# First full version of the fused two-layer SAGE-pool and three-layer GIN kernel: setup, segment-end search, five edge passes, dense phases and hand-written semaphores

A Trainium2 kernel in raw Bass, reviewed for correctness before it was run.

## The reference

~~~python
import numpy as np
import jax
import jax.numpy as jnp
def _softmax(x, axis=-1):
    return jax.nn.softmax(x, axis=axis)
def _gelu(x):
    return jax.nn.gelu(x, approximate=True)
def _silu(x):
    return jax.nn.silu(x)
def _sigmoid(x):
    return jax.nn.sigmoid(x)
def _layernorm(x, axis=-1, eps=1e-05):
    m = jnp.mean(x, axis=axis, keepdims=True)
    v = jnp.var(x, axis=axis, keepdims=True)
    return (x - m) / jnp.sqrt(v + eps)
def _scatter_add(tgt, idx, src, axis=0):
    return tgt.at[idx].add(src)
def _segment_sum(src, seg, n):
    return jax.ops.segment_sum(src, seg, n)
kernel_name = 'mk_gnn_preln_d2_gnn_r8_886263'
def setup_inputs(seed: int=0):
    np.random.seed(seed)
    _w = jnp.asarray
    def _rec_inputs():
        import jax
        import jax.numpy as jnp
        _gk = jax.random.key(seed)
        x = -0.000202 + 1 * jax.random.normal(jax.random.fold_in(_gk, 1), (12500, 64), jnp.float32)
        _s = jax.random.randint(jax.random.fold_in(_gk, 2), (200000,), 0, 12500, jnp.int32)
        _d = jax.random.randint(jax.random.fold_in(_gk, 3), (200000,), 0, 12500, jnp.int32)
        _loop = jnp.arange(12500, dtype=jnp.int32)
        src = jnp.concatenate([_s, _d, _loop])
        dst = jnp.concatenate([_d, _s, _loop])
        _o = jnp.argsort(dst, stable=True)
        src = src[_o]
        dst = dst[_o]
        edge_weight1 = jax.random.uniform(jax.random.fold_in(_gk, 13), (412500, 1), jnp.float32, 0.0, 0.999999)
        return (x, src, dst, edge_weight1)
    x, src, dst, edge_weight1 = _rec_inputs()
    def _L0_gnn_setup():
        import jax, jax.numpy as jnp
        import numpy as np
        N_NODES = 12500
        def _sage_pool_layer(x, src, dst, W_pool, b_pool, W_self, W_neigh, bias):
            m = jax.nn.relu(x[src] @ W_pool + b_pool)
            agg = jax.ops.segment_max(m, dst, num_segments=N_NODES)
            agg = jnp.where(jnp.isfinite(agg), agg, jnp.zeros((), x.dtype))
            return x @ W_self + agg @ W_neigh + bias
        key = jax.random.key(seed)
        ks = jax.random.split(key, 13)
        d = 64
        E = 200000
        s = 1.0 / np.sqrt(d)
        inp = {'x': jax.random.normal(ks[0], (N_NODES, d), jnp.float32), 'edge_src': jax.random.randint(ks[1], (E,), 0, N_NODES, jnp.int32), 'edge_dst': jax.random.randint(ks[2], (E,), 0, N_NODES, jnp.int32)}
        names = ['W_pool1', 'b_pool1', 'W_self1', 'W_neigh1', 'bias1', 'W_pool2', 'b_pool2', 'W_self2', 'W_neigh2', 'bias2']
        shapes = [(d, d), (d,), (d, d), (d, d), (d,)] * 2
        for name, shp, k in zip(names, shapes, ks[3:]):
            inp[name] = jax.random.uniform(k, shp, jnp.float32, -s, s)
        return inp
    _L0_gnn_all = _L0_gnn_setup()
    _L0_gnn_in = {k: v for k, v in _L0_gnn_all.items() if k in ('W_pool1', 'b_pool1', 'W_self1', 'W_neigh1', 'bias1', 'W_pool2', 'b_pool2', 'W_self2', 'W_neigh2', 'bias2')}
    del _L0_gnn_all
    def _L1_gnn_setup():
        import jax, jax.numpy as jnp
        import numpy as np
        N_NODES = 12500
        N_EDGES = 200000
        HID = 64
        N_LAYERS = 3
        BN_EPS = 1e-05
        key = jax.random.key(seed)
        ks = jax.random.split(key, 10)
        x = jax.random.normal(ks[0], (N_NODES, HID), dtype=jnp.float32)
        edge_index = jax.random.randint(ks[1], (2, N_EDGES), 0, N_NODES, dtype=jnp.int64)
        edge_atten = jax.random.uniform(ks[2], (N_EDGES, 1), dtype=jnp.float32)
        s = 1.0 / np.sqrt(HID)
        W1 = jax.random.normal(ks[3], (N_LAYERS, HID, HID), dtype=jnp.float32) * s
        b1 = jax.random.normal(ks[4], (N_LAYERS, HID), dtype=jnp.float32) * s
        gamma = jnp.ones((N_LAYERS, HID), dtype=jnp.float32)
        beta = jnp.zeros((N_LAYERS, HID), dtype=jnp.float32)
        W2 = jax.random.normal(ks[5], (N_LAYERS, HID, HID), dtype=jnp.float32) * s
        b2 = jax.random.normal(ks[6], (N_LAYERS, HID), dtype=jnp.float32) * s
        return {'x': x, 'edge_index': edge_index, 'edge_atten': edge_atten, 'W1': W1, 'b1': b1, 'gamma': gamma, 'beta': beta, 'W2': W2, 'b2': b2}
    _L1_gnn_all = _L1_gnn_setup()
    _L1_gnn_in = {k: v for k, v in _L1_gnn_all.items() if k in ('W1', 'b1', 'gamma', 'beta', 'W2', 'b2')}
    del _L1_gnn_all
    return {'x': x, 'src': src, 'dst': dst, 'edge_weight1': edge_weight1, 'L0_gnn_W_pool1': _L0_gnn_in['W_pool1'], 'L0_gnn_b_pool1': _L0_gnn_in['b_pool1'], 'L0_gnn_W_self1': _L0_gnn_in['W_self1'], 'L0_gnn_W_neigh1': _L0_gnn_in['W_neigh1'], 'L0_gnn_bias1': _L0_gnn_in['bias1'], 'L0_gnn_W_pool2': _L0_gnn_in['W_pool2'], 'L0_gnn_b_pool2': _L0_gnn_in['b_pool2'], 'L0_gnn_W_self2': _L0_gnn_in['W_self2'], 'L0_gnn_W_neigh2': _L0_gnn_in['W_neigh2'], 'L0_gnn_bias2': _L0_gnn_in['bias2'], 'L1_gnn_W1': _L1_gnn_in['W1'], 'L1_gnn_b1': _L1_gnn_in['b1'], 'L1_gnn_gamma': _L1_gnn_in['gamma'], 'L1_gnn_beta': _L1_gnn_in['beta'], 'L1_gnn_W2': _L1_gnn_in['W2'], 'L1_gnn_b2': _L1_gnn_in['b2']}
def reference(x, src, dst, edge_weight1, L0_gnn_W_pool1, L0_gnn_b_pool1, L0_gnn_W_self1, L0_gnn_W_neigh1, L0_gnn_bias1, L0_gnn_W_pool2, L0_gnn_b_pool2, L0_gnn_W_self2, L0_gnn_W_neigh2, L0_gnn_bias2, L1_gnn_W1, L1_gnn_b1, L1_gnn_gamma, L1_gnn_beta, L1_gnn_W2, L1_gnn_b2):
    import jax
    import jax.numpy as jnp
    def _L0_gnn_ref(x, edge_src, edge_dst, W_pool1, b_pool1, W_self1, W_neigh1, bias1, W_pool2, b_pool2, W_self2, W_neigh2, bias2):
        import jax, jax.numpy as jnp
        import numpy as np
        N_NODES = 12500
        def _sage_pool_layer(x, src, dst, W_pool, b_pool, W_self, W_neigh, bias):
            m = jax.nn.relu(x[src] @ W_pool + b_pool)
            agg = jax.ops.segment_max(m, dst, num_segments=N_NODES)
            agg = jnp.where(jnp.isfinite(agg), agg, jnp.zeros((), x.dtype))
            return x @ W_self + agg @ W_neigh + bias
        h = _sage_pool_layer(x, edge_src, edge_dst, W_pool1, b_pool1, W_self1, W_neigh1, bias1)
        h = jnp.tanh(h)
        h = _sage_pool_layer(h, edge_src, edge_dst, W_pool2, b_pool2, W_self2, W_neigh2, bias2)
        return h
    def _L1_gnn_ref(x, edge_index, edge_atten, W1, b1, gamma, beta, W2, b2):
        import jax, jax.numpy as jnp
        import numpy as np
        N_NODES = 12500
        N_EDGES = 200000
        HID = 64
        N_LAYERS = 3
        BN_EPS = 1e-05
        src = edge_index[0]
        dst = edge_index[1]
        n = x.shape[0]
        for i in range(N_LAYERS):
            msg = x[src] * edge_atten
            agg = jax.ops.segment_sum(msg, dst, num_segments=n)
            h = agg + x
            h = h @ W1[i] + b1[i]
            mu = jnp.mean(h, axis=0)
            var = jnp.var(h, axis=0)
            h = (h - mu) * jax.lax.rsqrt(var + BN_EPS) * gamma[i] + beta[i]
            h = jax.nn.relu(h)
            h = h @ W2[i] + b2[i]
            x = jax.nn.relu(h)
        return x
    edge_index = jnp.stack([src, dst])
    h = jnp.maximum(_layernorm(x, axis=-1), 0.0)
    x = x + _L0_gnn_ref(h, src, dst, L0_gnn_W_pool1, L0_gnn_b_pool1, L0_gnn_W_self1, L0_gnn_W_neigh1, L0_gnn_bias1, L0_gnn_W_pool2, L0_gnn_b_pool2, L0_gnn_W_self2, L0_gnn_W_neigh2, L0_gnn_bias2)
    h = jnp.maximum(_layernorm(x, axis=-1), 0.0)
    x = x + _L1_gnn_ref(h, edge_index, edge_weight1, L1_gnn_W1, L1_gnn_b1, L1_gnn_gamma, L1_gnn_beta, L1_gnn_W2, L1_gnn_b2)
    return x
_drawn_inputs = setup_inputs
def setup_inputs(seed=0):
    import zlib
    import numpy as np
    out = dict(_drawn_inputs(seed))
    spreads = {'L1_gnn_gamma': (1.0, 0.2), 'L1_gnn_beta': (0.0, 0.1)}
    factors = {'L0_gnn_b_pool1': 3.059, 'L1_gnn_b1': 8.0}
    for name, (base, spread) in spreads.items():
        noise = np.random.default_rng([zlib.crc32(name.encode()), seed]).standard_normal(out[name].shape)
        drawn = base * np.exp(spread * noise) if base else spread * noise
        out[name] = jnp.asarray(drawn.astype(out[name].dtype))
    for name, factor in factors.items():
        out[name] = (out[name] * factor).astype(out[name].dtype)
    return out
~~~

## The kernel

A first version; none has passed the check yet.

The kernel runs the whole pre-norm GNN on one core in raw Bass. Sorted edges are laid out 3224 per partition. In five passes the messages are gathered by `src`, folded along each partition with a running max or sum that resets at segment boundaries, and stored as per-edge states. Runs that cross partitions are repaired by a carry scan and a scatter, and each node then gathers its segment-end row, located by a two-level count search over `dst`. Dense layers run on block-diagonal weights over pairs of node tiles, and explicit semaphores let the engines overlap.

~~~python
from contextlib import ExitStack
import numpy as np
import concourse.bass as bass
from concourse import mybir
N, D, E = 12500, 64, 412500
P = 128
NT = -(-N // P)
LAST_ROWS = N - (P - 1) * NT
PAIRS = NT // 2
PER_GROUP = 4
NG = -(-PAIRS // PER_GROUP)
GROUPS = [(PER_GROUP * g, min(PAIRS, PER_GROUP * (g + 1))) for g in range(NG)]
SLOTS, SLOT_STEPS = 4, 13
TURN = SLOTS * SLOT_STEPS
HALF = TURN // 2
TURNS = -(-E // (P * TURN))
STEPS = TURNS * TURN
LAST_STEPS = E - (P - 1) * STEPS
ZERO_ROW = P * STEPS
PASSES = 5
MAX_PASSES = 2
ROW = 625
E_ROWS = E // ROW
HALF_SAMPLES = E_ROWS // 2
SEARCH_SLOTS = 4
LN_EPS = BN_EPS = 1e-5
def build(nc, io):
    F32, I32 = mybir.dt.float32, mybir.dt.int32
    ALU, ACT, AX = mybir.AluOpType, mybir.ActivationFunctionType, mybir.AxisListType
    ctx = ExitStack()
    with ctx:
        def sb(name, shape, dt=F32):
            return ctx.enter_context(nc.sbuf_tensor(name, shape, dt))
        def ps(name):
            return ctx.enter_context(nc.psum_tensor(name, [P, 512], F32))
        def sem(name):
            return ctx.enter_context(nc.semaphore(name))
        table = nc.dram_tensor("table", [P * NT, D], F32, kind="Internal").ap()
        states = nc.dram_tensor("states", [P * STEPS + 1, D], F32, kind="Internal").ap()
        table_rows = table.rearrange("(p t) f -> p (t f)", p=P)
        states_rows = states[0:P * STEPS, :].rearrange("(p j) f -> p (j f)", p=P)
        dst_rows = io["dst"].rearrange("(r c) -> r c", c=ROW)
        x_res = sb("x_res", [P, NT * D])
        node = sb("node", [P, NT * D])
        agg = sb("agg", [P, NT * D])
        feat = sb("feat", [P, PAIRS * P])
        src = sb("src", [P, STEPS], I32)
        same = sb("same", [P, STEPS])
        weight = sb("weight", [P, STEPS])
        dst = sb("dst_sb", [P, STEPS + 1], I32)
        idx_st = sb("idx_st", [P, TURN], I32)
        same_st = sb("same_st", [P, TURN])
        weight_st = sb("weight_st", [P, TURN])
        rows = sb("rows", [P, SLOTS, SLOT_STEPS, D])
        state = sb("state", [P, SLOTS, SLOT_STEPS, D])
        samples = sb("samples", [P, E_ROWS])
        sample_i = agg[0:1, NT * D - E_ROWS:].bitcast(I32)
        sample_f = agg[0:1, NT * D - 2 * E_ROWS:NT * D - E_ROWS]
        nval_i = sb("nval_i", [P, NT + 1], I32)
        nval = sb("nval", [P, NT + 1])
        cnt_rows = sb("cnt_rows", [P, NT + 1])
        row_idx = sb("row_idx", [P, NT + 1], I32)
        cnt_in = sb("cnt_in", [P, NT + 1])
        cnt = sb("cnt", [P, NT + 1])
        some = sb("some", [P, NT])
        ends_f = sb("ends_f", [P, NT])
        ends = sb("ends", [P, NT], I32)
        lead_flags = agg[:, 0:STEPS]
        lead = sb("lead", [P, 1])
        cont = sb("cont", [P, 1])
        whole = sb("whole", [P, 1])
        fix_f = sb("fix_f", [P, 1])
        base_i = sb("base_i", [P, 1], I32)
        fix_row = sb("fix_row", [P, 1], I32)
        whole_t = sb("whole_t", [D, P])
        carry = sb("carry", [D, P + 1])
        fixed_rows = sb("fixed_rows", [P, D])
        search_i = agg[:, 0:SEARCH_SLOTS * ROW].bitcast(I32).rearrange("p (s c) -> p s c", c=ROW)
        search_f = agg[:, SEARCH_SLOTS * ROW:2 * SEARCH_SLOTS * ROW].rearrange("p (s c) -> p s c", c=ROW)
        search_out = rows[:, :, :, :].rearrange("p s j f -> p (s j f)")
        agg_t = sb("agg_t", [P, 2, 512])
        ident = sb("ident", [P, P])
        ones = sb("ones", [1, P])
        stat = sb("stat", [P, 4, NT])
        centred = sb("centred", [P, 512])
        squares = sb("squares", [P, 512])
        bn = sb("bn", [P, PAIRS, 6])
        bn_mv = sb("bn_mv", [P, 2])
        bn_mean = sb("bn_mean", [P, 1])
        bn_dev = sb("bn_dev", [P, 1])
        bn_var = sb("bn_var", [P, 1])
        bn_std = sb("bn_std", [P, 1])
        bn_scale = sb("bn_scale", [P, 1])
        bn_shift = sb("bn_shift", [P, 1])
        fold = sb("fold", [P, P])
        W_NAMES = ["pool1", "self1", "neigh1", "pool2", "self2", "neigh2"] + \
            [f"w1_{i}" for i in range(3)] + [f"w2_{i}" for i in range(3)]
        W_FROM = [io["L0_gnn_W_pool1"], io["L0_gnn_W_self1"], io["L0_gnn_W_neigh1"],
                  io["L0_gnn_W_pool2"], io["L0_gnn_W_self2"], io["L0_gnn_W_neigh2"]] + \
            [io["L1_gnn_W1"][i] for i in range(3)] + [io["L1_gnn_W2"][i] for i in range(3)]
        w_all = sb("w_all", [P, len(W_NAMES), P])
        W = {n: w_all[:, i, :] for i, n in enumerate(W_NAMES)}
        ROWS_FROM = [("pool1", io["L0_gnn_b_pool1"]), ("pool2", io["L0_gnn_b_pool2"]),
                     ("out2", io["L0_gnn_bias2"])] + [(f"b2_{i}", io["L1_gnn_b2"][i]) for i in range(3)]
        bias_rows = sb("bias_rows", [1, len(ROWS_FROM), D])
        B_ROW = {n: bias_rows[:, i:i + 1, :] for i, (n, _) in enumerate(ROWS_FROM)}
        COLS_FROM = [("out1", io["L0_gnn_bias1"])] + [(f"{a}_{i}", io[b][i]) for i in range(3) for a, b in
                     (("b1", "L1_gnn_b1"), ("gamma", "L1_gnn_gamma"), ("beta", "L1_gnn_beta"))]
        cols = sb("cols", [P, len(COLS_FROM)])
        COL = {n: cols[:, i:i + 1] for i, (n, _) in enumerate(COLS_FROM)}
        PARAMS = 16 * (2 * len(W_FROM) + len(ROWS_FROM) + 2 * len(COLS_FROM))
        ps_t = [ps("ps_t0"), ps("ps_t1")]
        ps_f = [ps("ps_f0"), ps("ps_f1")]
        ps_m = [ps("ps_m0"), ps("ps_m1")]
        ps_tail = ps("ps_tail")
        ps_carry = ps("ps_carry")
        zeroed = sem("zeroed")
        x_in = sem("x_in")
        edges_in = sem("edges_in")
        weights_in = sem("weights_in")
        params_in = sem("params_in")
        consts = sem("consts")
        sample_in = sem("sample_in")
        sample_ready = sem("sample_ready")
        own = sem("own")
        same_ready = sem("same_ready")
        lead_ready = sem("lead_ready")
        ln_centred = sem("ln_centred")
        ln_squared = sem("ln_squared")
        ln_var = sem("ln_var")
        ln_root = sem("ln_root")
        ln_ready = sem("ln_ready")
        samples_ps = sem("samples_ps")
        whole_ps = sem("whole_ps")
        row_wanted = sem("row_wanted")
        row_in = [sem(f"row_in{s}") for s in range(SEARCH_SLOTS)]
        row_f = sem("row_f")
        row_counted = sem("row_counted")
        ends_ready = sem("ends_ready")
        table_in = sem("table_in")
        idx_staged = sem("idx_staged")
        same_staged = sem("same_staged")
        weight_staged = sem("weight_staged")
        gathered = [[sem(f"gathered{k}_{s}") for s in range(SLOTS)] for k in range(PASSES)]
        weighted = sem("weighted")
        state_zeroed = sem("state_zeroed")
        step_done = sem("step_done")
        stored = [sem(f"stored{s}") for s in range(SLOTS)]
        tail_t = sem("tail_t")
        carried = sem("carried")
        carry_t = sem("carry_t")
        fix_in = sem("fix_in")
        fixed = sem("fixed")
        fix_out = sem("fix_out")
        agg_in = [sem(f"agg_in{g}") for g in range(NG)]
        summed = sem("summed")
        transposed = sem("transposed")
        copied = sem("copied")
        mixed = sem("mixed")
        activated = sem("activated")
        bn_in = sem("bn_in")
        bn_ps = sem("bn_ps")
        bn_root = sem("bn_root")
        bn_ready = sem("bn_ready")
        normed = sem("normed")
        projected = sem("projected")
        emitted = sem("emitted")
        out_in = sem("out_in")
        IN_PHASES = {"summed": (3, 4, 5), "transposed": range(6), "copied": range(6),
                     "mixed": (1, 3, 4, 5), "activated": (1, 3, 4, 5), "normed": (3, 4, 5),
                     "projected": range(6), "emitted": range(6)}
        def nth(event, phase, g):
            return NG * list(IN_PHASES[event]).index(phase) + g + 1
        def agg_landed(k, g):
            return 16 * 2 * (GROUPS[g][1] - GROUPS[g][0]) * (k + 1)
        def span(g):
            a, b = GROUPS[g]
            return slice(a * P, b * P)
        def by_tile(ap):
            return ap.rearrange("p (t f) -> p t f", f=D)
        block = ctx.enter_context(nc.Block())
        TABLE_DMAS = NG
        @block.sync
        def _(sp):
            x_rows = io["x"][0:(P - 1) * NT, :].rearrange("(p t) f -> p (t f)", t=NT)
            sp.wait_ge(zeroed, 1)
            sp.dma_start(x_res[0:112, :], x_rows[0:112, :]).then_inc(x_in, 16)
            sp.dma_start(x_res[112:P - 1, :], x_rows[112:P - 1, :]).then_inc(x_in, 16)
            sp.dma_start(x_res[P - 1:P, 0:LAST_ROWS * D],
                         io["x"][(P - 1) * NT:N, :].rearrange("(p t) f -> p (t f)", p=1)).then_inc(x_in, 16)
            sp.dma_start(sample_i, io["dst"].rearrange("(r c) -> c r", c=ROW)[ROW - 1:ROW, :],
                         allow_slow_non_contiguous=True).then_inc(sample_in, 16)
            sp.wait_ge(zeroed, 4)
            def load_edges(to, name, at, done):
                full = io[name][0:(P - 1) * STEPS].rearrange("(p j) -> p j", j=STEPS)
                sp.dma_start(to[0:112, at:at + STEPS], full[0:112, :]).then_inc(done, 16)
                sp.dma_start(to[112:P - 1, at:at + STEPS], full[112:P - 1, :]).then_inc(done, 16)
                sp.dma_start(to[P - 1:P, at:at + LAST_STEPS],
                             io[name][(P - 1) * STEPS:E].rearrange("(p j) -> p j", p=1)).then_inc(done, 16)
                return full
            full = load_edges(dst, "dst", 1, edges_in)
            sp.dma_start(dst[1:P, 0:1], full[:, STEPS - 1:STEPS], allow_slow_non_contiguous=True).then_inc(edges_in, 16)
            load_edges(src, "src", 0, edges_in)
            load_edges(weight, "edge_weight1", 0, weights_in)
            sp.dma_start(states[ZERO_ROW:ZERO_ROW + 1, :], carry[0:1, 0:D]).then_inc(weights_in, 16)
            def store_table(phase):
                for g in range(NG):
                    sp.wait_ge(emitted, nth("emitted", phase, g))
                    sp.dma_start(table_rows[:, span(g)], node[:, span(g)]).then_inc(table_in, 16)
            for k in range(PASSES):
                store_table(k)
                def store_turn(turn):
                    for s in range(SLOTS):
                        sp.wait_ge(step_done, turn * TURN + (k * STEPS + (s + 1) * SLOT_STEPS))
                        sp.dma_start(states_rows[:, bass.ds(turn * (TURN * D) + s * SLOT_STEPS * D, SLOT_STEPS * D)],
                                     state[:, s, :, :].rearrange("p j f -> p (j f)")).then_inc(stored[s], 16)
                with sp.Fori(0, TURNS) as turn:
                    store_turn(turn)
            out_rows = io["out"][0:(P - 1) * NT, :].rearrange("(p t) f -> p (t f)", t=NT)
            for g in range(NG):
                sp.wait_ge(emitted, nth("emitted", PASSES, g))
                sp.dma_start(out_rows[0:112, span(g)], node[0:112, span(g)]).then_inc(out_in, 16)
                sp.dma_start(out_rows[112:P - 1, span(g)], node[112:P - 1, span(g)]).then_inc(out_in, 16)
            sp.dma_start(io["out"][(P - 1) * NT:N, :].rearrange("(p t) f -> p (t f)", p=1),
                         node[P - 1:P, 0:LAST_ROWS * D]).then_inc(out_in, 16)
            sp.wait_ge(out_in, 16 * (2 * NG + 1))
        @block.gpsimd
        def _(pool):
            pool.memset(ident[:, :], 0.0).then_inc(consts, 1)
            pool.memset(fold[:, :], 0.0).then_inc(consts, 1)
            pool.iota(nval_i[:, :], pattern=[[1, NT + 1]], base=-1, channel_multiplier=NT).then_inc(consts, 1)
            pool.iota(base_i[:, :], pattern=[[0, 1]], base=0, channel_multiplier=STEPS).then_inc(consts, 1)
            pool.wait_ge(consts, 4)
            pool.affine_select(out=ident[:, :], in_=ident[:, :], compare_op=ALU.not_equal, fill=1.0,
                               base=0, pattern=[[-1, P]], channel_multiplier=1).then_inc(consts, 1)
            for n, off in enumerate((0, D, -D)):
                pool.affine_select(out=fold[:, :], in_=fold[:, :], compare_op=ALU.not_equal, fill=0.5,
                                   base=off, pattern=[[-1, P]], channel_multiplier=1).then_inc(consts, 1)
                pool.wait_ge(consts, 6 + n)
            pool.wait_ge(row_wanted, 1)
            for t in range(NT + 1):
                s = t % SEARCH_SLOTS
                if t >= SEARCH_SLOTS:
                    pool.wait_ge(row_f, t - SEARCH_SLOTS + 1)
                pool.indirect_dma_start(
                    out=search_i[:, s, :], out_offset=None, in_=dst_rows,
                    in_offset=bass.IndirectOffsetOnAxis(ap=row_idx[:, t:t + 1], axis=0)).then_inc(row_in[s], 16)
            for k in range(PASSES):
                pool.wait_ge(table_in, 16 * TABLE_DMAS * (k + 1))
                def gather_turn(turn):
                    for half in range(2):
                        pool.wait_ge(idx_staged, turn * 2 + (k * 2 * TURNS + half + 1))
                        for j in range(half * HALF, (half + 1) * HALF):
                            s, i = divmod(j, SLOT_STEPS)
                            pool.indirect_dma_start(
                                out=rows[:, s, i, :], out_offset=None, in_=table,
                                in_offset=bass.IndirectOffsetOnAxis(ap=idx_st[:, j:j + 1], axis=0),
                            ).then_inc(gathered[k][s], 16)
                with pool.Fori(0, TURNS) as turn:
                    gather_turn(turn)
                for s in range(SLOTS):
                    pool.wait_ge(stored[s], 16 * TURNS * (k + 1))
                if k == 0:
                    pool.wait_ge(ends_ready, 1)
                    pool.wait_ge(weights_in, 64)
                fix_at = bass.IndirectOffsetOnAxis(ap=fix_row[:, :], axis=0)
                pool.indirect_dma_start(out=fixed_rows[:, :], out_offset=None, in_=states,
                                        in_offset=fix_at).then_inc(fix_in, 16)
                pool.wait_ge(fixed, k + 1)
                pool.indirect_dma_start(out=states, out_offset=fix_at, in_=fixed_rows[:, :],
                                        in_offset=None).then_inc(fix_out, 16)
                pool.wait_ge(fix_out, 16 * (k + 1))
                for t in range(NT):
                    pool.indirect_dma_start(
                        out=agg[:, t * D:(t + 1) * D], out_offset=None, in_=states,
                        in_offset=bass.IndirectOffsetOnAxis(ap=ends[:, t:t + 1], axis=0),
                    ).then_inc(agg_in[t // (2 * PER_GROUP)], 16)
        @block.scalar
        def _(sc):
            sc.wait_ge(zeroed, 8)
            for n, w in enumerate(W_FROM):
                sc.dma_start(w_all[0:D, n, 0:D], w).then_inc(params_in, 16)
                sc.dma_start(w_all[D:P, n, D:P], w).then_inc(params_in, 16)
            for n, (_, b) in enumerate(ROWS_FROM):
                sc.dma_start(bias_rows[0:1, n, :], b.rearrange("(a f) -> a f", a=1)).then_inc(params_in, 16)
            for n, (_, b) in enumerate(COLS_FROM):
                for half in range(2):
                    sc.dma_start(cols[half * D:(half + 1) * D, n:n + 1],
                                 b.rearrange("(f a) -> f a", a=1),
                                 allow_slow_non_contiguous=True).then_inc(params_in, 16)
            def copy_transposed(phase, g, to, free):
                sc.wait_ge(transposed, nth("transposed", phase, g))
                if free is not None:
                    sc.wait_ge(*free)
                n = (GROUPS[g][1] - GROUPS[g][0]) * P
                sc.copy(to[:, 0:n], ps_t[g % 2][:, 0:n]).then_inc(copied, 1)
            sc.wait_ge(ln_centred, 1)
            sc.activation(feat[:, :], node[:, :], ACT.Square).then_inc(ln_squared, 1)
            sc.wait_ge(ln_var, 1)
            sc.activation(stat[:, 3, :], stat[:, 2, :], ACT.Sqrt).then_inc(ln_root, 1)
            for g in range(NG):
                copy_transposed(0, g, feat[:, span(g)], None)
            for t in range(NT + 1):
                s = t % SEARCH_SLOTS
                sc.wait_ge(row_in[s], 16 * (t // SEARCH_SLOTS + 1))
                if t >= SEARCH_SLOTS:
                    sc.wait_ge(row_counted, t - SEARCH_SLOTS + 1)
                sc.copy(search_f[:, s, :], search_i[:, s, :]).then_inc(row_f, 1)
            for k in range(PASSES):
                def stage_turn(turn, first):
                    for half in range(2):
                        if not first:
                            sc.wait_ge(step_done, turn * TURN + (k * STEPS + (half + 1) * HALF - TURN))
                        elif k:
                            sc.wait_ge(step_done, k * STEPS)
                        here = slice(half * HALF, (half + 1) * HALF)
                        there = bass.ds(turn * TURN + half * HALF, HALF)
                        sc.copy(idx_st[:, here], src[:, there]).then_inc(idx_staged, 1)
                        sc.copy(same_st[:, here], same[:, there]).then_inc(same_staged, 1)
                        if k >= MAX_PASSES:
                            sc.copy(weight_st[:, here], weight[:, there]).then_inc(weight_staged, 1)
                if k == 0:
                    sc.wait_ge(edges_in, 16 * 7)
                    sc.wait_ge(same_ready, 1)
                if k == MAX_PASSES:
                    sc.wait_ge(weights_in, 64)
                stage_turn(0, True)
                with sc.Fori(1, TURNS) as turn:
                    stage_turn(turn, False)
                phase = k + 1
                if k < MAX_PASSES:
                    for g in range(NG):
                        uses = "mixed" if k == 0 else "projected"
                        free = None
                        if g >= 2:
                            free = (mixed, nth("mixed", phase, g - 2)) if k == 0 else \
                                (projected, nth("projected", phase, g - 2))
                        copy_transposed(phase, g, agg_t[:, g % 2, :], free)
                        if k == 0:
                            if g == 0:
                                sc.wait_ge(params_in, PARAMS)
                            sc.wait_ge(mixed, nth("mixed", phase, g))
                            n = (GROUPS[g][1] - GROUPS[g][0]) * P
                            sc.activation(feat[:, span(g)], ps_f[g % 2][:, 0:n], ACT.Tanh,
                                          bias=COL["out1"]).then_inc(activated, 1)
                        else:
                            sc.wait_ge(ln_var, g + 2)
                            t0, t1 = 2 * GROUPS[g][0], 2 * GROUPS[g][1]
                            sc.activation(stat[:, 3, t0:t1], stat[:, 2, t0:t1], ACT.Sqrt).then_inc(ln_root, 1)
                else:
                    i = k - MAX_PASSES
                    for g in range(NG):
                        copy_transposed(phase, g, agg_t[:, g % 2, :],
                                        (mixed, nth("mixed", phase, g - 2)) if g >= 2 else None)
                        sc.wait_ge(mixed, nth("mixed", phase, g))
                        n = (GROUPS[g][1] - GROUPS[g][0]) * P
                        sc.activation(feat[:, span(g)], ps_f[g % 2][:, 0:n], ACT.Identity,
                                      bias=COL[f"b1_{i}"]).then_inc(activated, 1)
                    sc.wait_ge(bn_in, 3 * i + 3)
                    sc.activation(bn_std[:, :], bn_var[:, :], ACT.Sqrt).then_inc(bn_root, 1)
                    sc.wait_ge(bn_ready, i + 1)
                    for g in range(NG):
                        sc.activation(feat[:, span(g)], feat[:, span(g)], ACT.Relu, bias=bn_shift[:, :],
                                      scale=bn_scale[:, :]).then_inc(normed, 1)
        @block.vector
        def _(v):
            owned = [0]
            def then(instruction):
                owned[0] += 1
                instruction.then_inc(own, 1)
                v.wait_ge(own, owned[0])
            v.memset(x_res[:, LAST_ROWS * D:], 0.0).then_inc(zeroed, 1)
            v.memset(dst[:, 1 + LAST_STEPS:], N).then_inc(zeroed, 1)
            v.memset(src[:, LAST_STEPS:], 0).then_inc(zeroed, 1)
            v.memset(weight[:, LAST_STEPS:], 0.0).then_inc(zeroed, 1)
            v.memset(carry[:, :], 0.0).then_inc(zeroed, 1)
            v.memset(dst[0:1, 0:1], -1).then_inc(zeroed, 1)
            v.memset(ones[:, :], 1.0).then_inc(zeroed, 1)
            v.memset(w_all[:, :, :], 0.0).then_inc(zeroed, 1)
            v.wait_ge(x_in, 48)
            then(v.tensor_reduce(stat[:, 0, :], by_tile(x_res[:, :]), AX.X, ALU.add))
            then(v.tensor_scalar(stat[:, 1, :], stat[:, 0, :], -1.0 / D, None, ALU.mult))
            v.tensor_tensor(by_tile(node[:, :]), by_tile(x_res[:, :]),
                            stat[:, 1, :, None].broadcast_to([P, NT, D]), ALU.add).then_inc(ln_centred, 1)
            v.wait_ge(sample_in, 16)
            v.tensor_copy(sample_f, sample_i).then_inc(sample_ready, 1)
            v.wait_ge(ln_squared, 1)
            then(v.tensor_reduce(stat[:, 0, :], by_tile(feat[:, :]), AX.X, ALU.add))
            v.tensor_scalar(stat[:, 2, :], stat[:, 0, :], 1.0 / D, LN_EPS, ALU.mult, ALU.add).then_inc(ln_var, 1)
            v.wait_ge(ln_root, 1)
            then(v.reciprocal(stat[:, 0, :], stat[:, 3, :]))
            v.scalar_tensor_tensor(by_tile(node[:, :]), by_tile(node[:, :]), 0.0,
                                   stat[:, 0, :, None].broadcast_to([P, NT, D]), ALU.max, ALU.mult).then_inc(ln_ready, 1)
            v.wait_ge(edges_in, 16 * 7)
            v.wait_ge(zeroed, 6)
            v.tensor_tensor(same[:, :], dst[:, 1:STEPS + 1], dst[:, 0:STEPS], ALU.is_equal).then_inc(same_ready, 1)
            v.wait_ge(same_ready, 1)
            def emit_relu(phase, g):
                v.wait_ge(projected, nth("projected", phase, g))
                n = (GROUPS[g][1] - GROUPS[g][0]) * P
                v.tensor_scalar(node[:, span(g)], ps_m[g % 2][:, 0:n], 0.0, None, ALU.max).then_inc(emitted, 1)
            for g in range(NG):
                emit_relu(0, g)
            then(v.tensor_tensor(lead_flags[:, :], dst[:, 1:STEPS + 1], dst[:, 0:1].broadcast_to([P, STEPS]),
                                 ALU.is_equal))
            then(v.tensor_reduce(lead[:, :], lead_flags[:, :], AX.X, ALU.add))
            then(v.tensor_scalar(cont[:, :], lead[:, :], 0.0, None, ALU.is_gt))
            v.tensor_scalar(whole[:, :], lead[:, :], float(STEPS), None, ALU.is_equal).then_inc(lead_ready, 1)
            v.wait_ge(consts, 4)
            then(v.tensor_copy(fix_f[:, :], base_i[:, :]))
            then(v.tensor_scalar(lead[:, :], lead[:, :], -1.0, 0.0, ALU.add, ALU.max))
            then(v.tensor_tensor(fix_row[:, :], fix_f[:, :], lead[:, :], ALU.add))
            v.wait_ge(samples_ps, 1)
            for h, bank in enumerate(ps_f):
                then(v.tensor_copy(samples[:, h * HALF_SAMPLES:(h + 1) * HALF_SAMPLES], bank[:, 0:HALF_SAMPLES]))
            then(v.tensor_copy(nval[:, :], nval_i[:, :]))
            v.wait_ge(whole_ps, 1)
            then(v.tensor_copy(whole_t[:, :], ps_tail[0:D, 0:P]))
            for t in range(NT + 1):
                last = v.tensor_scalar(search_out[:, (t % 4) * E_ROWS:(t % 4 + 1) * E_ROWS], samples[:, :],
                                       nval[:, t:t + 1], None, ALU.is_le, ALU.add, accum_out=cnt_rows[:, t:t + 1])
            then(last)
            then(v.tensor_scalar(cnt_rows[:, :], cnt_rows[:, :], float(E_ROWS - 1), None, ALU.min))
            v.tensor_copy(row_idx[:, :], cnt_rows[:, :]).then_inc(row_wanted, 1)
            for t in range(NT + 1):
                v.wait_ge(row_f, t + 1)
                v.tensor_scalar(search_out[:, (t % 4) * ROW:(t % 4 + 1) * ROW], search_f[:, t % SEARCH_SLOTS, :],
                                nval[:, t:t + 1], None, ALU.is_le, ALU.add,
                                accum_out=cnt_in[:, t:t + 1]).then_inc(row_counted, 1)
            v.wait_ge(row_counted, NT + 1)
            then(v.scalar_tensor_tensor(cnt[:, :], cnt_rows[:, :], float(ROW), cnt_in[:, :], ALU.mult, ALU.add))
            then(v.tensor_tensor(some[:, :], cnt[:, 1:NT + 1], cnt[:, 0:NT], ALU.is_gt))
            then(v.scalar_tensor_tensor(ends_f[:, :], cnt[:, 1:NT + 1], -float(1 + ZERO_ROW), some[:, :],
                                        ALU.add, ALU.mult))
            v.tensor_scalar(ends[:, :], ends_f[:, :], float(ZERO_ROW), None, ALU.add).then_inc(ends_ready, 1)
            last_state = state[:, SLOTS - 1, SLOT_STEPS - 1, :]
            for k in range(PASSES):
                weighs = k >= MAX_PASSES
                op = ALU.add if weighs else ALU.max
                v.memset(last_state, 0.0).then_inc(state_zeroed, 1)
                v.wait_ge(state_zeroed, k + 1)
                def fold_turn(turn, first):
                    for s in range(SLOTS):
                        half, at = divmod(s * SLOT_STEPS, HALF)
                        v.wait_ge(gathered[k][s], turn * (16 * SLOT_STEPS) + 16 * SLOT_STEPS)
                        if at == 0:
                            v.wait_ge(same_staged, turn * 2 + (k * 2 * TURNS + half + 1))
                            if weighs:
                                v.wait_ge(weight_staged, turn * 2 + ((k - MAX_PASSES) * 2 * TURNS + half + 1))
                        if weighs:
                            w = weight_st[:, s * SLOT_STEPS:(s + 1) * SLOT_STEPS]
                            v.tensor_tensor(rows[:, s, :, :], rows[:, s, :, :],
                                            w[:, :, None].broadcast_to([P, SLOT_STEPS, D]), ALU.mult).then_inc(weighted, 1)
                            v.wait_ge(weighted, turn * SLOTS + ((k - MAX_PASSES) * SLOTS * TURNS + s + 1))
                        if not first:
                            v.wait_ge(stored[s], turn * 16 + 16 * TURNS * k)
                        for i in range(SLOT_STEPS):
                            j = s * SLOT_STEPS + i
                            before = state[:, s, i - 1, :] if i else state[:, (s - 1) % SLOTS, SLOT_STEPS - 1, :]
                            if not (first and j == 0 and k == 0):
                                v.wait_ge(step_done, turn * TURN + (k * STEPS + j))
                            v.scalar_tensor_tensor(state[:, s, i, :], before, same_st[:, j:j + 1], rows[:, s, i, :],
                                                   ALU.mult, op).then_inc(step_done, 1)
                fold_turn(0, True)
                with v.Fori(1, TURNS) as turn:
                    fold_turn(turn, False)
                v.wait_ge(tail_t, k + 1)
                v.tensor_tensor_scan(carry[:, 1:P + 1], whole_t[:, :], ps_tail[0:D, 0:P], 0.0,
                                     ALU.mult, op).then_inc(carried, 1)
                v.wait_ge(carry_t, k + 1)
                v.wait_ge(fix_in, 16 * (k + 1))
                v.scalar_tensor_tensor(fixed_rows[:, :], ps_carry[:, 0:D], cont[:, :], fixed_rows[:, :],
                                       ALU.mult, op).then_inc(fixed, 1)
                phase = k + 1
                if k == 0:
                    for g in range(NG):
                        emit_relu(phase, g)
                elif k == 1:
                    for g in range(NG):
                        a, b = GROUPS[g]
                        t0, t1, n = 2 * a, 2 * b, (b - a) * P
                        v.wait_ge(projected, nth("projected", phase, g))
                        then(v.tensor_tensor(x_res[:, span(g)], x_res[:, span(g)], ps_m[g % 2][:, 0:n], ALU.add))
                        then(v.tensor_reduce(stat[:, 0, t0:t1], by_tile(x_res[:, span(g)]), AX.X, ALU.add))
                        then(v.tensor_scalar(stat[:, 1, t0:t1], stat[:, 0, t0:t1], -1.0 / D, None, ALU.mult))
                        then(v.tensor_tensor(by_tile(centred[:, 0:n]), by_tile(x_res[:, span(g)]),
                                             stat[:, 1, t0:t1, None].broadcast_to([P, t1 - t0, D]), ALU.add))
                        then(v.tensor_tensor(squares[:, 0:n], centred[:, 0:n], centred[:, 0:n], ALU.mult))
                        then(v.tensor_reduce(stat[:, 0, t0:t1], by_tile(squares[:, 0:n]), AX.X, ALU.add))
                        v.tensor_scalar(stat[:, 2, t0:t1], stat[:, 0, t0:t1], 1.0 / D, LN_EPS,
                                        ALU.mult, ALU.add).then_inc(ln_var, 1)
                        v.wait_ge(ln_root, g + 2)
                        then(v.reciprocal(stat[:, 0, t0:t1], stat[:, 3, t0:t1]))
                        v.scalar_tensor_tensor(by_tile(node[:, span(g)]), by_tile(centred[:, 0:n]), 0.0,
                                               stat[:, 0, t0:t1, None].broadcast_to([P, t1 - t0, D]),
                                               ALU.max, ALU.mult).then_inc(emitted, 1)
                        v.wait_ge(emitted, nth("emitted", phase, g))
                else:
                    i = k - MAX_PASSES
                    def pair_stats(g):
                        v.wait_ge(activated, nth("activated", phase, g))
                        for q in range(*GROUPS[g]):
                            real = P if 2 * q < LAST_ROWS else P - 1
                            last = v.bn_stats(bn[:, q, :], feat[:, q * P:q * P + real])
                        return last
                    for g in range(NG):
                        v.wait_ge(agg_in[g], agg_landed(k, g))
                        v.tensor_tensor(agg[:, span(g)], agg[:, span(g)], node[:, span(g)], ALU.add).then_inc(summed, 1)
                        if g >= 2:
                            pair_stats(g - 2)
                    pair_stats(NG - 2)
                    then(pair_stats(NG - 1))
                    v.bn_aggr(bn_mv[:, :], bn[:, :, :].rearrange("p q s -> p (q s)")).then_inc(bn_in, 1)
                    v.wait_ge(bn_ps, 2 * i + 1)
                    then(v.tensor_copy(bn_mean[:, :], ps_tail[:, 0:1]))
                    then(v.tensor_tensor(bn_dev[:, :], bn_mv[:, 0:1], bn_mean[:, :], ALU.subtract))
                    then(v.tensor_tensor(bn_dev[:, :], bn_dev[:, :], bn_dev[:, :], ALU.mult))
                    v.tensor_tensor(bn_dev[:, :], bn_dev[:, :], bn_mv[:, 1:2], ALU.add).then_inc(bn_in, 1)
                    v.wait_ge(bn_ps, 2 * i + 2)
                    v.tensor_scalar(bn_var[:, :], ps_tail[:, 1:2], BN_EPS, None, ALU.add).then_inc(bn_in, 1)
                    v.wait_ge(bn_root, i + 1)
                    then(v.reciprocal(bn_dev[:, :], bn_std[:, :]))
                    then(v.tensor_tensor(bn_scale[:, :], bn_dev[:, :], COL[f"gamma_{i}"], ALU.mult))
                    then(v.tensor_tensor(bn_mean[:, :], bn_mean[:, :], bn_scale[:, :], ALU.mult))
                    v.tensor_tensor(bn_shift[:, :], COL[f"beta_{i}"], bn_mean[:, :], ALU.subtract).then_inc(bn_ready, 1)
                    for g in range(NG):
                        if k < PASSES - 1:
                            emit_relu(phase, g)
                        else:
                            v.wait_ge(projected, nth("projected", phase, g))
                            n = (GROUPS[g][1] - GROUPS[g][0]) * P
                            v.scalar_tensor_tensor(node[:, span(g)], ps_m[g % 2][:, 0:n], 0.0, x_res[:, span(g)],
                                                   ALU.max, ALU.add).then_inc(emitted, 1)
        @block.tensor
        def _(pe):
            def transpose_group(phase, g, of, ready):
                pe.wait_ge(*ready)
                n = nth("transposed", phase, g)
                if n > 2:
                    pe.wait_ge(copied, n - 2)
                a, b = GROUPS[g]
                for q in range(a, b):
                    last = pe.transpose(ps_t[g % 2][:, (q - a) * P:(q - a + 1) * P], of[:, q * P:(q + 1) * P], ident[:, :])
                last.then_inc(transposed, 1)
            def bank_free(phase, g):
                n = nth("projected", phase, g)
                if n > 2:
                    pe.wait_ge(emitted, n - 2)
            def project(phase, g, bias, parts):
                a, b = GROUPS[g]
                n = (b - a) * P
                pe.matmul(ps_m[g % 2][:, 0:n], ones[:, :], bias.broadcast_to([1, n // D, D]), start=True, stop=False)
                for q in range(a, b):
                    for m, (of, w) in enumerate(parts):
                        last = pe.matmul(ps_m[g % 2][:, (q - a) * P:(q - a + 1) * P],
                                         of[:, (q - a) * P:(q - a + 1) * P], w, start=False,
                                         stop=m == len(parts) - 1)
                last.then_inc(projected, 1)
            pe.wait_ge(consts, 8)
            pe.wait_ge(zeroed, 7)
            pe.wait_ge(params_in, PARAMS)
            for g in range(NG + 1):
                if g < NG:
                    transpose_group(0, g, node, (ln_ready, 1))
                if g >= 1:
                    pe.wait_ge(copied, nth("copied", 0, g - 1))
                    bank_free(0, g - 1)
                    project(0, g - 1, B_ROW["pool1"], [(feat[:, span(g - 1)], W["pool1"])])
            pe.wait_ge(sample_ready, 1)
            for h, bank in enumerate(ps_f):
                last = pe.matmul(bank[:, 0:HALF_SAMPLES], ones[:, :], sample_f[0:1, h * HALF_SAMPLES:(h + 1) * HALF_SAMPLES],
                                 start=True, stop=True)
            last.then_inc(samples_ps, 1)
            pe.wait_ge(lead_ready, 1)
            pe.matmul(ps_tail[0:D, 0:P], whole[:, :].broadcast_to([P, D]), ident[:, :], start=True,
                      stop=True).then_inc(whole_ps, 1)
            for k in range(PASSES):
                pe.wait_ge(step_done, (k + 1) * STEPS)
                pe.transpose(ps_tail[0:D, 0:P], state[:, SLOTS - 1, SLOT_STEPS - 1, :], ident[:, :]).then_inc(tail_t, 1)
                pe.wait_ge(carried, k + 1)
                pe.transpose(ps_carry[:, 0:D], carry[:, 0:P], ident[0:D, 0:D]).then_inc(carry_t, 1)
                phase = k + 1
                if k == 0:
                    for g in range(NG + 2):
                        if g < NG:
                            transpose_group(phase, g, agg, (agg_in[g], agg_landed(k, g)))
                        if 1 <= g <= NG:
                            c = g - 1
                            n = (GROUPS[c][1] - GROUPS[c][0]) * P
                            pe.wait_ge(copied, nth("copied", phase, c))
                            if c >= 2:
                                pe.wait_ge(activated, nth("activated", phase, c - 2))
                            pe.matmul(ps_f[c % 2][:, 0:n], W["self1"], feat[:, span(c)], start=True, stop=False)
                            pe.matmul(ps_f[c % 2][:, 0:n], W["neigh1"], agg_t[:, c % 2, 0:n], start=False,
                                      stop=True).then_inc(mixed, 1)
                        if g >= 2:
                            c = g - 2
                            pe.wait_ge(activated, nth("activated", phase, c))
                            bank_free(phase, c)
                            project(phase, c, B_ROW["pool2"], [(feat[:, span(c)], W["pool2"])])
                elif k == 1:
                    for g in range(NG + 1):
                        if g < NG:
                            transpose_group(phase, g, agg, (agg_in[g], agg_landed(k, g)))
                        if g >= 1:
                            c = g - 1
                            pe.wait_ge(copied, nth("copied", phase, c))
                            bank_free(phase, c)
                            project(phase, c, B_ROW["out2"],
                                    [(feat[:, span(c)], W["self2"]), (agg_t[:, c % 2, :], W["neigh2"])])
                else:
                    i = k - MAX_PASSES
                    for g in range(NG + 1):
                        if g < NG:
                            transpose_group(phase, g, agg, (summed, nth("summed", phase, g)))
                        if g >= 1:
                            c = g - 1
                            n = (GROUPS[c][1] - GROUPS[c][0]) * P
                            pe.wait_ge(copied, nth("copied", phase, c))
                            if nth("mixed", phase, c) > 2:
                                pe.wait_ge(activated, nth("activated", phase, c) - 2)
                            pe.matmul(ps_f[c % 2][:, 0:n], W[f"w1_{i}"], agg_t[:, c % 2, 0:n], start=True,
                                      stop=True).then_inc(mixed, 1)
                    pe.wait_ge(bn_in, 3 * i + 1)
                    pe.matmul(ps_tail[:, 0:1], fold[:, :], bn_mv[:, 0:1], start=True, stop=True).then_inc(bn_ps, 1)
                    pe.wait_ge(bn_in, 3 * i + 2)
                    pe.matmul(ps_tail[:, 1:2], fold[:, :], bn_dev[:, :], start=True, stop=True).then_inc(bn_ps, 1)
                    for g in range(NG):
                        pe.wait_ge(normed, nth("normed", phase, g))
                        bank_free(phase, g)
                        project(phase, g, B_ROW[f"b2_{i}"], [(feat[:, span(g)], W[f"w2_{i}"])])
_INS = ["x", "src", "dst", "edge_weight1",
        "L0_gnn_W_pool1", "L0_gnn_b_pool1", "L0_gnn_W_self1", "L0_gnn_W_neigh1", "L0_gnn_bias1",
        "L0_gnn_W_pool2", "L0_gnn_b_pool2", "L0_gnn_W_self2", "L0_gnn_W_neigh2", "L0_gnn_bias2",
        "L1_gnn_W1", "L1_gnn_b1", "L1_gnn_gamma", "L1_gnn_beta", "L1_gnn_W2", "L1_gnn_b2"]
def kernel(**inputs):
    import concourse.bacc as bacc
    from concourse.bass_utils import run_bass_kernel_spmd
    nc = bacc.Bacc("TRN2", target_bir_lowering=False, num_devices=1)
    arrays, io = {}, {}
    for name in _INS:
        a = np.ascontiguousarray(inputs[name])
        if name == "edge_weight1":
            a = a.reshape(-1)
        arrays[f"in_{name}"] = a
        io[name] = nc.dram_tensor(f"in_{name}", a.shape, mybir.dt.from_np(a.dtype), kind="ExternalInput").ap()
    io["out"] = nc.dram_tensor("out", [N, D], mybir.dt.float32, kind="ExternalOutput").ap()
    build(nc, io)
    r = run_bass_kernel_spmd(nc, [arrays], core_ids=[0])
    return r.results[0]["out"]
~~~

## The check

The check is the build for the chip, then a run in the instruction-level simulator with its race detector on. The run must end, and the outputs must be finite and agree with the reference within bounds. The ways it can end:

A. it passes
B. a data race: two accesses to the same memory (SBUF, PSUM or DRAM) that nothing orders, a PSUM bank conflict among them
C. a semaphore race: a wait that different increments can meet, or an increment or clear that is not ordered with a wait and can change what the wait sees
D. deadlock or hang: instructions wait on each other for ever, whether the build finds the cycle, the simulator stops, or the run times out
E. NaN or inf turns up in an output or on the way
F. wrong values: finite, but they differ from the reference by more than the check allows
G. a read of memory that was never written or still holds another tile's data, or an access out of bounds
H. the build refuses the kernel: no space, an operand or instruction that the hardware rules do not allow, or a check of the builder such as low-precision accumulation
I. the chip stops the program with an error

## The review, before the run

Constants: NT=98, LAST_ROWS=54, PAIRS=49, NG=13, TURN=52, TURNS=62, STEPS=3224, LAST_STEPS=3052, ZERO_ROW=412672, E_ROWS=660.

**Setup memsets against SP (least trusted).** Vector increments `zeroed` in this order: x_res 1, dst tail 2, src tail 3, weight tail 4, `carry` 5, `dst[0:1,0:1]` 6, ones 7, w_all 8. SP executes `sp.wait_ge(zeroed, 4)`. After the edge loads it issues `sp.dma_start(states[ZERO_ROW:ZERO_ROW + 1, :], carry[0:1, 0:D])`. That DMA reads `carry`, whose memset is the fifth increment, and SP has no later wait on `zeroed`. The ten DMA issues in between probably give the memset time to finish, but nothing orders the write before the read.

The same DMA has a second gap. Only `weights_in` reports its completion, and only Pool and ScalarE wait on that. Vector's pass-0 `tensor_tensor_scan(carry[:, 1:P + 1], ...)` overwrites columns 1..63 of the source row after waiting on `tail_t`, which does not follow from `weights_in`.

**`rows` used as search scratch.** `search_out` aliases `rows`. In the second search loop Vector writes `(t % 4) * ROW`, so t=96 covers elements 0..624, which lies in slot 0. ScalarE's last row copy (t=98) waits only for `row_counted >= 95`. It then stages indices and increments `idx_staged`. Pool's first gather into `rows[:, 0, 0, :]` waits on `table_in` and `idx_staged`; `ends_ready` is waited on only after the pass-0 gathers. Vector's ops t=95..98 are therefore unordered with those gathers: a write-write overlap.

**Checked and found sound.**
- Gather reuse: halves are 26 steps, exactly two slots. Staging of turn n waits for the matching half of turn n-1, so `rows`, `idx_st`, `same_st` and `weight_st` are free. `gathered[k][s]` reaches 16·13 per turn, with no later turn in flight at the wait.
- Stores: Vector waits `turn*16 + 16*TURNS*k` before rewriting a slot. Turn 0 of a later pass is ordered through Pool's `stored` wait, `agg_in`, `emitted` and `table_in`.
- `agg_in`: eight DMAs per group and two in the last, matching `agg_landed`.
- `edges_in` 7 DMAs, `weights_in` 4, `params_in` 50, `out_in` 27: every wait takes the full total.
- PSUM: eight banks. `ps_t`, `ps_f` and `ps_m` alternate with n-2 waits. NG is odd, so bank 0 repeats across a phase edge, but the table round trip orders that.
- The bias matmul opens the bank with `start=True`.
- `agg` aliases: `search_f` ends at 5000 and `sample_f` starts at 4952 on partition 0. The overlap is harmless because `samples_ps` precedes `row_wanted`.
- Deadlock: the transpose/copy/mix/project pipelines were followed for all three phase kinds, and each wait has an earlier producer.
- SBUF: about 207 kB per partition, against roughly 208 KiB usable by the Trainium skill's "SBUF — State Buffer" page.

**Numerics and indices.** Segment counts stay below 2^24, so they are exact in fp32. Padding nodes select ZERO_ROW. The leading-run fix rows are distinct per partition. Batch-norm counts are 27·128+22·127=6250 on each half, so the 0.5 fold is exact. Relu messages are non-negative, so zero is neutral for max. Padded x rows are zeroed, and eps keeps them finite.

**Residual build risk.** The bias operand is shaped `[1, n // D, D]` against a flat output, and `accum_out` is used with `scalar2=None`. Both look intended, but neither can be confirmed from the text.

The missing orders are probably harmless in elapsed time. A detector that follows semaphore edges still has to report them, first at the `carry` read.

A 6%, B 73%, C 3%, D 4%, E 1%, F 4%, G 3%, H 5%, I 1%

Forecast: B

## The result

The version failed with a data race.

~~~text
RaceCondition: Single-core race (core 0)
READ(carry) without proper synchronization with prior op WRITE(carry) which is DVE instruction #5, but this READ is only synchronized with DVE instructions through #4. The current op is SDMA packets on HWDGE queue of SP (qSPDynamicHW) engines 0 (#14 on engine 0).
Prior Instruction I-4216 : DVE Memset out=[dt.float32@carry_set:[[129, 64], [1, 129]]] mode=Const constant=0  update:S[zeroed]++1
Current Instruction I-68 :  SP DMACopy out=[dt.float32@states_set+26411008:[[64, 1], [1, 64]]] in=[dt.float32@carry_set:[[129, 1], [1, 64]]] queue=qSPDynamicHW mode=Copy oob_is_err=True cce_op=AluOpType.bypass single_packet=False ant_dge_precooked=True  update:S[weights_in]+=16
~~~

## The repair

A later version passed the same check. Against the failing version:

~~~diff
--- before.py
+++ after.py
@@ -77,7 +77,7 @@
         fixed_rows = sb("fixed_rows", [P, D])
         search_i = agg[:, 0:SEARCH_SLOTS * ROW].bitcast(I32).rearrange("p (s c) -> p s c", c=ROW)
         search_f = agg[:, SEARCH_SLOTS * ROW:2 * SEARCH_SLOTS * ROW].rearrange("p (s c) -> p s c", c=ROW)
-        search_out = rows[:, :, :, :].rearrange("p s j f -> p (s j f)")
+        search_out = state[:, :, :, :].rearrange("p s j f -> p (s j f)")
         agg_t = sb("agg_t", [P, 2, 512])
         ident = sb("ident", [P, P])
         ones = sb("ones", [1, P])
@@ -190,7 +190,7 @@
                          io["x"][(P - 1) * NT:N, :].rearrange("(p t) f -> p (t f)", p=1)).then_inc(x_in, 16)
             sp.dma_start(sample_i, io["dst"].rearrange("(r c) -> c r", c=ROW)[ROW - 1:ROW, :],
                          allow_slow_non_contiguous=True).then_inc(sample_in, 16)
-            sp.wait_ge(zeroed, 4)
+            sp.wait_ge(zeroed, 6)
             def load_edges(to, name, at, done):
                 full = io[name][0:(P - 1) * STEPS].rearrange("(p j) -> p j", j=STEPS)
                 sp.dma_start(to[0:112, at:at + STEPS], full[0:112, :]).then_inc(done, 16)
@@ -237,6 +237,7 @@
                 pool.affine_select(out=fold[:, :], in_=fold[:, :], compare_op=ALU.not_equal, fill=0.5,
                                    base=off, pattern=[[-1, P]], channel_multiplier=1).then_inc(consts, 1)
                 pool.wait_ge(consts, 6 + n)
+            staged_next = ctx.enter_context(pool.register("staged_next"))
             pool.wait_ge(row_wanted, 1)
             for t in range(NT + 1):
                 s = t % SEARCH_SLOTS
@@ -246,10 +247,12 @@
                     out=search_i[:, s, :], out_offset=None, in_=dst_rows,
                     in_offset=bass.IndirectOffsetOnAxis(ap=row_idx[:, t:t + 1], axis=0)).then_inc(row_in[s], 16)
             for k in range(PASSES):
-                pool.wait_ge(table_in, 16 * TABLE_DMAS * (k + 1))
+                pool.reg_mov(staged_next, k * 2 * TURNS + 1)
                 def gather_turn(turn):
                     for half in range(2):
-                        pool.wait_ge(idx_staged, turn * 2 + (k * 2 * TURNS + half + 1))
+                        pool.wait_ge(idx_staged, staged_next)
+                        pool.reg_add(staged_next, staged_next, 1)
+                        pool.wait_ge(table_in, 16 * TABLE_DMAS * (k + 1))
                         for j in range(half * HALF, (half + 1) * HALF):
                             s, i = divmod(j, SLOT_STEPS)
                             pool.indirect_dma_start(
@@ -417,17 +420,16 @@
             v.wait_ge(whole_ps, 1)
             then(v.tensor_copy(whole_t[:, :], ps_tail[0:D, 0:P]))
             for t in range(NT + 1):
-                last = v.tensor_scalar(search_out[:, (t % 4) * E_ROWS:(t % 4 + 1) * E_ROWS], samples[:, :],
-                                       nval[:, t:t + 1], None, ALU.is_le, ALU.add, accum_out=cnt_rows[:, t:t + 1])
-            then(last)
+                then(v.tensor_scalar(search_out[:, 0:E_ROWS], samples[:, :], nval[:, t:t + 1], None,
+                                     ALU.is_le, ALU.add, accum_out=cnt_rows[:, t:t + 1]))
             then(v.tensor_scalar(cnt_rows[:, :], cnt_rows[:, :], float(E_ROWS - 1), None, ALU.min))
             v.tensor_copy(row_idx[:, :], cnt_rows[:, :]).then_inc(row_wanted, 1)
             for t in range(NT + 1):
                 v.wait_ge(row_f, t + 1)
-                v.tensor_scalar(search_out[:, (t % 4) * ROW:(t % 4 + 1) * ROW], search_f[:, t % SEARCH_SLOTS, :],
+                v.tensor_scalar(search_out[:, 0:ROW], search_f[:, t % SEARCH_SLOTS, :],
                                 nval[:, t:t + 1], None, ALU.is_le, ALU.add,
                                 accum_out=cnt_in[:, t:t + 1]).then_inc(row_counted, 1)
-            v.wait_ge(row_counted, NT + 1)
+                v.wait_ge(row_counted, t + 1)
             then(v.scalar_tensor_tensor(cnt[:, :], cnt_rows[:, :], float(ROW), cnt_in[:, :], ALU.mult, ALU.add))
             then(v.tensor_tensor(some[:, :], cnt[:, 1:NT + 1], cnt[:, 0:NT], ALU.is_gt))
             then(v.scalar_tensor_tensor(ends_f[:, :], cnt[:, 1:NT + 1], -float(1 + ZERO_ROW), some[:, :],
@@ -554,7 +556,7 @@
                     for m, (of, w) in enumerate(parts):
                         last = pe.matmul(ps_m[g % 2][:, (q - a) * P:(q - a + 1) * P],
                                          of[:, (q - a) * P:(q - a + 1) * P], w, start=False,
-                                         stop=m == len(parts) - 1)
+                                         stop=q == b - 1 and m == len(parts) - 1)
                 last.then_inc(projected, 1)
             pe.wait_ge(consts, 8)
             pe.wait_ge(zeroed, 7)
~~~

## Which parts matter

Each of these was run through the same check:

- the repair without its part at lines 249 to 252 (from `pool.wait_ge(table_in, 16 * TABLE_DMAS * (k + 1))`) of the failing version: passed the check
- the repair without its part at lines 80 to 80 (from `search_out = rows[:, :, :, :].rearrange("p s j f -> p (s j f)")`) of the failing version: failed with a data race ("RaceCondition: Single-core race (core 0) / WRITE(rows) without proper synchronization with prior op WRITE(rows) which is DVE instruction #241, but this WRITE is only synchronized with DVE instructions through #237. The current op is SDMA packets on SWDGE queue 0 (qPoolDynamic) engines 0,1,2,3,4,5,6,7,8,9,10,11,12,13,14,15 (#99 on engine 0). / Prior Instruction I-4776 : DVE TensorScalarPtr wait:S[row_f]>=99 out=[dt.float32@rows_set:[[3328, 128], [1, 625]], dt.float32@cnt_in_set+98:[[99, 128], [1, 1]]] in=[dt.float32@agg_set+3750:[[6272, 128], [1, 625]], d")
- the repair without its part at lines 420 to 422 (from `last = v.tensor_scalar(search_out[:, (t % 4) * E_ROWS:(t % 4 + 1) * E_`) of the failing version: failed with a data race ("RaceCondition: Single-core race (core 0) / WRITE(state) without proper synchronization with prior op WRITE(state) which is DVE instruction #42, but this WRITE is only synchronized with DVE instructions through #41. / Prior Instruction I-4280 : DVE TensorScalarPtr wait:S[own]>=14 out=[dt.float32@state_set:[[3328, 128], [1, 660]], dt.float32@cnt_rows_set:[[99, 128], [1, 1]]] in=[dt.float32@samples_set:[[660, 128], [1, 660]], dt.float32@nval_set:[[99, 128], [1, 1]]] op0=AluOpType.is_le reverse0=False op1=AluOpType.add reverse1=False apply_transpose=False is")
- only the part of the repair at lines 80 to 80 (from `search_out = rows[:, :, :, :].rearrange("p s j f -> p (s j f)")`) of the failing version: failed with a data race, as before
- only the part of the repair at lines 240 to 240 (from `pool.wait_ge(row_wanted, 1)`) of the failing version: failed with a data race, as before
- only the part of the repair at lines 420 to 422 (from `last = v.tensor_scalar(search_out[:, (t % 4) * E_ROWS:(t % 4 + 1) * E_`) of the failing version: failed with a data race, as before

## Why

**First report.** Vector's opening memsets each add one to `zeroed`. `v.memset(carry[:, :], 0.0).then_inc(zeroed, 1)` is the fifth in code order. SP's last wait on that semaphore is `sp.wait_ge(zeroed, 4)`. Ten edge-load DMAs follow, and then `sp.dma_start(states[ZERO_ROW:ZERO_ROW + 1, :], carry[0:1, 0:D])` reads `carry`. A count of four proves only the memsets of `x_res`, `dst`, `src` and `weight`. The tool says the same: the write is DVE instruction #5 and the read is synchronized "only ... through #4". The ten DMAs in between are elapsed time, not an order.

`sp.wait_ge(zeroed, 6)` removes this race and is a real cure, because the read now follows completion of the memset. By the count, 5 would cover `carry`; that was not run. This line was not run alone, nor was the repair run without it. Three runs that kept only another part failed "as before". The two failing runs that kept this line reported other races instead.

**Two more races stood behind it.**

*Search scratch in `rows`.* Without the `search_out` change, the run fails on `WRITE(rows)`: a SWDGE packet against DVE #241, ordered only through #237. Counting Vector's instructions, the first search loop is #42 to #140, the two fix-ups are #141 and #142, and the second loop is #143 to #241. So #241 is t=98 (the message shows `cnt_in_set+98`) and #237 is t=94. This is ScalarE's `sc.wait_ge(row_counted, t - SEARCH_SLOTS + 1)` at t=98, which asks for 95. ScalarE then stages indices and Pool starts gathering into `rows`, with nothing covering t=95..98. Moving the scratch to `state` removes the conflict: Vector writes `state` next, and SP reads it only after `step_done`.

*Scratch rotation in the first search loop.* Without the change at lines 420 to 422, the run fails on `WRITE(state)` against DVE #42, ordered only through #41. #42 is t=0: it waits `own>=14`, and fourteen `then` calls precede the loop. The loop rotates four regions, so the first later write to the same bytes is at t=4, and no wait stands between. `then(...)` on every trip supplies it. The failing version has the same rotation, in `rows`.

So the carry line alone would not have passed: two runs that kept it still failed.

**Parts unrelated or unsettled.** The Pool rewrite at lines 249 to 252 is not needed, since the repair without it passed. The register declared at line 240 serves only that rewrite. The new `stop=` expression touches none of the reported buffers; it was not isolated. The second search loop was already ordered on reuse, because ScalarE's row copy for t waits for Vector's t-4. Its new `v.wait_ge(row_counted, t + 1)` goes with the change to a single region. That part was not isolated either.

## On a chip

The `carry` read is unordered on a chip too, since the Trainium skill's "Trainium Architecture — The Big Picture" has engines meet only through semaphores; an early read would put stale bytes in the zero row, which with these inputs the padding nodes alone select, since every real node has a self loop. From the code, ten DMA issues stand before it and one short memset remains, so harm is unlikely, but nothing forbids it and no chip run is shown. The rotation race is between writes to scratch that nothing reads, so it cannot change a value, while the `rows` race could overwrite gathered data with comparison flags.

## The review in hindsight

The letter and the first cause were right. The deciding step numbered the memsets and set "whose memset is the fifth increment" against the wait for 4. The second finding also held: "t=95..98 are therefore unordered with those gathers" is the gap between #237 and #241 in the later run.

There are at least two flaws. The review missed the first search loop. It traced `search_out` only against Pool and never asked what orders t=4 after t=0 on Vector itself. `(t % 4) * E_ROWS` with a single `then(last)` after the loop shows it.

It also claimed "The same DMA has a second gap", because `tail_t` "does not follow from `weights_in`". The passing version leaves that untouched. The path it did not follow is `v.wait_ge(stored[s], ...)`, which Vector passes from turn 1 on, before the scan. Those stores follow the zero-row DMA on the same SP queue and span 128 partitions. The tool puts the zero-row DMA on engine 0. By the Trainium skill's "DMA: Bandwidth & Descriptors", such a store uses all 16 engines, and an increment lands only after that engine's earlier writes. That this is why the checker accepts it is inferred.

## What to carry to other kernels

When one semaphore counts several setup writes of one in-order engine, number the increments and compare each reader's wait with the number of the write it needs; instructions in between that wait on nothing order nothing. Check scratch that borrows another buffer at its last few trips against the buffer's next user, because a sliding-window wait leaves the final trips uncovered. Under this checker, rotating scratch on Vector also needs a wait or an explicit drain before a region is written again. After the first reported race, look for others: here two more stood behind it.
